# A change to a kernel

A Trainium2 kernel in Tile. Each change is traced through the code before it is run; then its result is given, and at the end why.

## The inputs

From the reference program:

~~~python
kernel_name = 'mk_conv_preact_d2_conv_nhwc96_8543c6'
~~~

The reference program's inputs, by name, type and shape:

~~~text
x: float32 [16, 64, 64, 96]
L0_conv_W1: float32 [384, 96]
L0_conv_b1: float32 [384]
L0_conv_W2: float32 [96, 384]
L0_conv_b2: float32 [96]
L0_conv_coef: float32 [384, 3]
L1_conv_in_proj_w: float32 [384, 96]
L1_conv_conv_w: float32 [192, 1, 3, 3]
L1_conv_conv_b: float32 [192]
L1_conv_x_proj_weight: float32 [4, 38, 192]
L1_conv_dt_projs_weight: float32 [4, 192, 6]
L1_conv_dt_projs_bias: float32 [4, 192]
L1_conv_A_logs: float32 [768, 16]
L1_conv_Ds: float32 [768]
L1_conv_out_norm_w: float32 [192]
L1_conv_out_norm_b: float32 [192]
L1_conv_out_proj_w: float32 [96, 192]
~~~

## The kernel

This version passes the check below. Parts that the changes do not touch are left out, as marked.

~~~python
from contextlib import ExitStack
import numpy as np
import concourse.bass as bass
import concourse.tile as tile
from concourse import mybir
from concourse._compat import with_exitstack
F32 = mybir.dt.float32
AF = mybir.ActivationFunctionType
ALU = mybir.AluOpType
AX = mybir.AxisListType
PSUM = bass.MemoryType.PSUM
C = 96
HW = 64
L = HW * HW
UPS = 100
PP = 25
PG = 5
HB = 3
DI = 2 * C
NS = 16
ND = 4
RANK = 6
T = 1024
NT = L // T
NQ = 4
QT = T // NQ
TB = 512
GEPS = 1e-5
NEPS = 1e-5
BOTH = "natural_log_exp_and_others"
WAIT = -1
VEC = -2
LIGHT = -3
@with_exitstack
def tile_two_blocks(
    ctx: ExitStack, tc: tile.TileContext,
    x, xc, w1, w1t, b1, w2t, b2, coef, inpt, convw, convb, xpt, dtw, alog, dsk, onw, onb, opt,
    up, down, fold, ident, gmask, pmat, bumps, out,
):
    nc = tc.nc
    B = x.shape[0]
    const = ctx.enter_context(tc.tile_pool(name="const", bufs=1))
    dram = ctx.enter_context(tc.tile_pool(name="dram", bufs=2, space=bass.MemoryType.DRAM))
    dimg = ctx.enter_context(tc.tile_pool(name="dimg", bufs=3, space=bass.MemoryType.DRAM))
    def load(src, name):
        t = const.tile(list(src.shape), F32, name=name)
        nc.sync.dma_start(out=t, in_=src)
        return t
    w1t_s = load(w1t, "w1t_s")
    b1_s = load(b1, "b1_s")
# ... lines 51 to 61 left out
    zwt_s = const.tile([C, DI], F32, name="zwt_s")
    nc.sync.dma_start(out=zwt_s, in_=inpt[:, DI:2 * DI])
    half_s = const.tile([128, 128], F32, name="half_s")
    nc.vector.tensor_scalar(half_s, ident_s, 0.5, None, ALU.mult)
    nc.vector.tensor_scalar(dtw_s, dtw_s, 0.5, None, ALU.mult)
    one_s = const.tile([128, 1], F32, name="one_s")
    nc.gpsimd.memset(one_s, 1.0)
    eps_g = const.tile([128, 1], F32, name="eps_g")
    nc.gpsimd.memset(eps_g, GEPS)
    eps_n = const.tile([128, 1], F32, name="eps_n")
    nc.gpsimd.memset(eps_n, NEPS)
    mean_s = const.tile([128, C], F32, name="mean_s")
    nc.gpsimd.memset(mean_s, 1.0 / DI)
    w2c_s = const.tile([128, HB, C], F32, name="w2c_s")
    mt_s = const.tile([C, C], F32, name="mt_s")
    cb_s = const.tile([C, 1], F32, name="cb_s")
    wtap_s = const.tile([C, 9, DI], F32, name="wtap_s")
    pd_s = const.tile([128, 2, DI], F32, name="pd_s")
    ow_s = const.tile([128, 2, C], F32, name="ow_s")
    ob_s = const.tile([128, 2, C], F32, name="ob_s")
    ro_s = const.tile([128, C], F32, name="ro_s")
    with tc.tile_pool(name="setup", bufs=1) as sp, tc.tile_pool(name="setup_ps", bufs=1, space=PSUM) as spp:
        w1_r = sp.tile([128, HB, C], F32, name="w1_r")
        nc.sync.dma_start(out=w1_r, in_=w1)
        w2_r = sp.tile([128, HB, C], F32, name="w2_r")
        nc.sync.dma_start(out=w2_r, in_=w2t)
        cf = sp.tile([128, HB, 3], F32, name="cf")
        nc.sync.dma_start(out=cf, in_=coef)
        b2_r = sp.tile([C, 1], F32, name="b2_r")
        nc.sync.dma_start(out=b2_r, in_=b2)
        w2c1 = sp.tile([128, HB, C], F32, name="w2c1")
        cv = sp.tile([128, HB], F32, name="cv")
# ... lines 94 to 99 left out
        m_ps = spp.tile([C, C], F32, name="m_ps")
# ... lines 101 to 103 left out
        cb_ps = spp.tile([C, 1], F32, name="cb_ps")
# ... lines 105 to 107 left out
        inx = sp.tile([C, DI], F32, name="inx")
        nc.sync.dma_start(out=inx, in_=inpt[:, 0:DI])
        cw = sp.tile([C, 9, DI], F32, name="cw")
# ... lines 111 to 115 left out
        dsk_r = sp.tile([128, 2, ND], F32, name="dsk_r")
        nc.sync.dma_start(out=dsk_r, in_=dsk)
        dsum = sp.tile([128, 2], F32, name="dsum")
        nc.vector.tensor_reduce(dsum, dsk_r, AX.X, ALU.add)
        nc.vector.memset(dsum[0:64, 1:2], 1.0)
        on_r = sp.tile([128, 2, 2], F32, name="on_r")
        nc.sync.dma_start(out=on_r[:, :, 0], in_=onw)
        nc.sync.dma_start(out=on_r[:, :, 1], in_=onb)
        op_r = sp.tile([128, 2, C], F32, name="op_r")
# ... lines 125 to 134 left out
    b16 = ctx.enter_context(tc.tile_pool(name="b16", bufs=1))
    b18 = ctx.enter_context(tc.tile_pool(name="b18", bufs=1))
    b2p = ctx.enter_context(tc.tile_pool(name="b2", bufs=12))
    small = ctx.enter_context(tc.tile_pool(name="small", bufs=1))
    lin = const.tile([C, C], F32, name="lin")
    banks = []
    def bank(shape, name):
        return banks[-1].tile(shape, F32, name=name, tag="bank")
    def piece(shape, name):
        return b2p.tile(shape, F32, name=name, tag="piece")
    def parts(out, in_, n=4):
        step = L // n
        for i in range(n):
            nc.sync.dma_start(out=out[:, step * i:step * i + step], in_=in_[:, step * i:step * i + step])
    def norm(xt, s=None):
        if s is None:
            s = small.tile([C, 8], F32, name="gs")
            for t in range(8):
                junk = piece([C, TB], "junk")
                nc.scalar.activation(junk, xt[:, TB * t:TB * t + TB], AF.Identity, accum_out=s[:, t:t + 1])
                if t < 7:
                    yield LIGHT
        m_ps = bank([C, 8], "m_ps")
        nc.tensor.matmul(m_ps, lhsT=gmask_s, rhs=s, start=True, stop=True)
        yield
        junk8 = small.tile([C, 8], F32, name="junk8")
        nmean = small.tile([C, 1], F32, name="nmean")
        nc.scalar.activation(junk8, m_ps, AF.Identity, scale=-1.0, accum_out=nmean)
        s2 = small.tile([C, 8], F32, name="gs2")
        for t in range(8):
            junk = piece([C, TB], "junk")
            nc.scalar.activation(
                junk, xt[:, TB * t:TB * t + TB], AF.Square, bias=nmean, accum_out=s2[:, t:t + 1]
            )
            if t < 7:
                yield LIGHT
        v_ps = bank([C, 8], "v_ps")
        nc.tensor.matmul(v_ps, lhsT=gmask_s, rhs=s2, start=True, stop=True)
        yield
        var = small.tile([C, 1], F32, name="var")
        nc.scalar.activation(junk8, v_ps, AF.Identity, accum_out=var)
        rg = small.tile([C, 1], F32, name="rg")
        nc.scalar.activation(var, var, AF.Ln, bias=eps_g[0:C])
        nc.scalar.activation(rg, var, AF.Exp, scale=-0.5)
        nb = small.tile([C, 1], F32, name="nb")
        nc.scalar.activation(nb, nmean, AF.Identity, scale=rg)
        return rg, nb
    def front(mi):
        x_h = x[mi]
        made = image[mi] = {
            "xs": dimg.tile([3, 128, L], F32, name="xs_d"),
            "z": dimg.tile([DI, L], F32, name="z_d"),
            "x1": dimg.tile([C, L], F32, name="x1_d"),
        }
        xt = b16.tile([C, L], F32, name="xt", tag="b16")
        parts(xt, xc[mi])
        for _ in range(2):
# ... lines 192 to 198 left out
        shift = small.tile([C, 1], F32, name="shift")
        nc.vector.tensor_add(shift, k_ps, cb_s)
        nc.vector.tensor_add(lin, lin_ps, ident_s[0:C, 0:C])
        s_d = dram.tile([UPS, HW, C], F32, name="s_d")
        def fetch_x(cg):
            xr = []
            for i in range(2):
                t = piece([128, 8, HW], "xr")
                for a in range(2):
                    c0 = 48 * a + 16 * cg + 8 * i
                    nc.sync.dma_start(out=t[64 * a:64 * a + 64], in_=x_h[:, c0:c0 + 8, :])
                xr.append(t)
            return xr
        def widen(t1, g):
            ps = bank([C, PG, UPS], "xu_ps")
            for p in range(PG):
                nc.tensor.matmul(
                    ps[:, p, :], lhsT=t1[:, PG * g + p, :], rhs=up_s[0:HW, :], start=True, stop=True
                )
            return ps
        def normed(ps):
            xu = piece([C, PG, UPS], "xu")
            nc.scalar.activation(xu, ps, AF.Identity, scale=rg, bias=nb)
            return xu
        t2 = []
        def narrow():
            d_ps = bank([128, PG * C], "d_ps")
            for a in range(2):
                nc.tensor.matmul(
                    d_ps[64 * a:64 * a + 64], lhsT=down_s, rhs=t2[a].rearrange("q p c -> q (p c)"),
                    start=True, stop=True, skip_group_check=True,
                )
            t2.clear()
            return d_ps
        def stow(sd, row):
            for a in range(2):
                nc.sync.dma_start(
                    out=s_d[row + PG * a:row + PG * a + PG].rearrange("p j c -> j p c"),
                    in_=sd[64 * a:64 * a + 64].rearrange("j (p c) -> j p c", c=C),
                )
        def keep_o(o_ps):
            t2.append(piece([UPS, PG, C], "t2"))
            nc.scalar.copy(t2[-1], o_ps)
        u_ps, o_ps, d_ps, rows = None, None, None, []
        def empty(p0):
            nonlocal u_ps, o_ps, d_ps
            if u_ps is not None:
                for cg, ps in u_ps:
                    for a in range(2):
                        c0 = 48 * a + 16 * cg
                        nc.scalar.copy(t1[:, :, c0:c0 + 16], ps[a].rearrange("w c p -> w p c"))
            if o_ps is not None:
                t2.append(piece([UPS, PG, C], "t2"))
                nc.scalar.copy(t2[-1], o_ps)
            if d_ps is not None:
                sd = piece([128, PG * C], "sd")
                nc.scalar.copy(sd, d_ps)
                stow(sd, rows.pop(0))
            u_ps = o_ps = d_ps = None
        asked = [fetch_x(0), fetch_x(1)]
        yield
        for p0 in range(0, UPS, PP):
            t1 = b18.tile([HW, PP, C], F32, name="t1", tag="b18")
            for cg in range(3):
                empty(p0)
                xr = asked.pop(0)
                u_ps = [(cg, [bank([HW, 16, PP], "u_ps") for _ in range(2)])]
                for k in range(16):
# ... lines 267 to 279 left out
            for g in range(PP // PG):
# ... lines 281 to 283 left out
                def grow(j):
                    h_ps.append(bank([128, PG * UPS], "h_ps"))
                    nc.tensor.matmul(
                        h_ps[j], lhsT=w1t_s[:, 128 * j:128 * (j + 1)],
                        rhs=xu.rearrange("c p q -> c (p q)"), start=True, stop=True,
                    )
                def square(j):
                    hsq.append(piece([128, PG * UPS], "hsq"))
                    nc.scalar.activation(hsq[j], h_ps[j], AF.Square, bias=b1_s[:, j:j + 1])
# ... lines 293 to 299 left out
                if more:
                    xu_ps = widen(t1, g + 1)
                elif p0 + PP < UPS:
                    asked += [fetch_x(0), fetch_x(1)]
                yield
# ... lines 305 to 308 left out
                for p in range(PG):
                    for j in range(HB):
# ... lines 311 to 313 left out
                        )
                if len(t2) == 2:
                    rows.append(row - 2 * PG)
                    d_ps = narrow()
                yield
        empty(p0)
        rows.append(row - PG)
        d_ps = narrow()
        yield
        empty(p0)
        def fetch_s(first, n):
            t = b18.tile([UPS, n, C], F32, name="s", tag="b18")
            for k in range(0, n, 8):
                nc.sync.dma_start(out=t[:, k:k + 8, :], in_=s_d[:, first + k:first + k + 8, :])
            return t, first
        JS = 40
        yield
        s, s_first = fetch_s(0, JS)
        for _ in range(2):
            yield
        x1 = xt
        x1v = x1.rearrange("c (h w) -> c h w", w=HW)
        sums = small.tile([C, 8], F32, name="gs")
        done = {}
        def put(j0):
            nc.scalar.activation(
                x1v[:, :, j0:j0 + 8], done.pop(j0).rearrange("c w h -> c h w"), AF.Identity, bias=shift,
                accum_out=sums[:, j0 // 8:j0 // 8 + 1],
            )
        for j0 in range(0, HW, 8):
# ... lines 344 to 350 left out
            nc.tensor.matmul(
                done[j0].rearrange("c w h -> c h w"), lhsT=lin, rhs=x1v[:, :, j0:j0 + 8], start=True, stop=False,
                skip_group_check=True,
            )
            for j in range(8):
                nc.tensor.matmul(
                    done[j0][:, j, :], lhsT=s[:, j0 + j - s_first, :], rhs=down_s, start=False, stop=True,
                    skip_group_check=True,
                )
            yield LIGHT
        for j0 in sorted(done):
            put(j0)
        parts(made["x1"], x1)
        rg, nb = yield from norm(x1, sums)
        xgp = b18.tile([C, HW + 2, HW + 2], F32, name="xgp", tag="b18")
        for edge in (xgp[:, 0, :], xgp[:, HW + 1, :], xgp[:, 1:HW + 1, 0], xgp[:, 1:HW + 1, HW + 1]):
            nc.vector.memset(edge, 0.0)
        for t in range(8):
            nc.scalar.activation(
                xgp[:, 8 * t + 1:8 * t + 9, 1:HW + 1],
                x1[:, TB * t:TB * t + TB].rearrange("c (h w) -> c h w", w=HW), AF.Identity, scale=rg, bias=nb,
            )
            yield LIGHT
        for i, n, tiles, both in ((1, 64, 4, 4), (0, 128, 8, 0)):
            col = b16.tile([128, tiles * TB], F32, name="col", tag="b16")
            halves = [(n * k, t0) for k, t0 in enumerate((0, both)[:128 // n])]
            turned = None
            def turn(t, row, z):
                nc.scalar.copy(
                    col.rearrange("c (w h) -> c w h", w=HW)[:, :, 8 * t:8 * t + 8],
                    row.rearrange("c (h w) -> c w h", w=HW),
                )
                for p, t0 in halves:
                    cols = slice(TB * (t + t0), TB * (t + t0) + TB)
                    nc.sync.dma_start(out=made["xs"][2 * i, 0:n, cols], in_=row[p:p + n])
                    nc.sync.dma_start(out=made["z"][128 * i:128 * i + n, cols], in_=z[p:p + n])
            for t in range(tiles):
                c_ps = bank([128, 8, HW], "c_ps")
                if turned is not None:
                    turn(*turned)
                for tap in range(9):
                    dy, dx = divmod(tap, 3)
                    for p, t0 in halves:
                        h0 = 8 * (t + t0) + dy
                        nc.tensor.matmul(
                            c_ps[p:p + n], lhsT=wtap_s[:, tap, 128 * i:128 * i + n],
                            rhs=xgp[:, h0:h0 + 8, dx:dx + HW], start=(tap == 0), stop=(tap == 8),
                            skip_group_check=True,
                        )
                    if tap in (3, 6):
                        yield
                z_ps = bank([128, 8, HW], "z_ps")
                for p, t0 in halves:
                    h0 = 8 * (t + t0) + 1
                    nc.tensor.matmul(
                        z_ps[p:p + n], lhsT=zwt_s[:, 128 * i:128 * i + n], rhs=xgp[:, h0:h0 + 8, 1:HW + 1],
                        start=True, stop=True, skip_group_check=True,
                    )
                yield WAIT
                row, z = piece([128, TB], "row"), piece([128, TB], "z")
                nc.scalar.activation(row, c_ps.rearrange("c h w -> c (h w)"), AF.Silu, bias=convb_s[:, i:i + 1])
                nc.scalar.activation(z, z_ps.rearrange("c h w -> c (h w)"), AF.Silu)
                nc.scalar.preload_act_table_set(BOTH)
                turned = t, row, z
                yield
            turn(*turned)
            if i == 0:
                parts(made["xs"][1], col)
            else:
                for p, t0 in halves:
                    to = made["xs"][2, 64:128, :].rearrange("c (w h) -> c w h", h=HW)
                    for w0 in range(0, HW, 16):
                        nc.sync.dma_start(
                            out=to[:, w0:w0 + 16, 8 * t0:8 * t0 + 32],
                            in_=col[p:p + n].rearrange("c (w h) -> c w h", w=HW)[:, w0:w0 + 16, :],
                        )
    def finish(mi):
        y_d, xs_d, z_d, x1_d = (image[mi][k] for k in ("y", "xs", "z", "x1"))
        ycol = [b18.tile([128, L], F32, name="ycol0", tag="b18"), b16.tile([64, L], F32, name="ycol1", tag="b16")]
        parts(ycol[0], y_d[1, 0:128, :])
        parts(ycol[1], y_d[1, 128:DI, :], 2)
        def fetch_y(t):
            cols = slice(TB * t, TB * t + TB)
            y0, u0, yu = piece([128, TB], "y0"), piece([128, TB], "u0"), piece([128, TB], "yu")
            nc.sync.dma_start(out=y0, in_=y_d[0, 0:128, cols])
            nc.sync.dma_start(out=u0, in_=xs_d[0, :, cols])
            nc.sync.dma_start(out=yu[0:64], in_=y_d[0, 128:DI, cols])
            nc.sync.dma_start(out=yu[64:128], in_=xs_d[2, 0:64, cols])
            return y0, u0, yu
        def centre(t, ob, n):
            oc = slice(128 * ob, 128 * ob + n)
            y_ps = bank([n, 8, HW], "yc")
            y0, u0, yu = into
            for i, (w, of) in enumerate(((pmat_s[:, 0, oc], y0), (pd_s[:, 0, oc], u0), (pd_s[:, 1, oc], yu))):
                nc.tensor.matmul(
                    y_ps, lhsT=w, rhs=of.rearrange("c (h w) -> c h w", w=HW), start=(i == 0), stop=False
                )
            for i in range(2):
                nc.tensor.matmul(
                    y_ps.rearrange("c h w -> c w h"), lhsT=pmat_s[0:128 if i == 0 else 64, i, oc],
                    rhs=ycol[i].rearrange("c (w h) -> c w h", h=HW)[:, :, 8 * t:8 * t + 8],
                    start=False, stop=(i == 1),
                )
            return y_ps.rearrange("c h w -> c (h w)")
        def squared(yc, n):
            sq = piece([128, TB], "sq")
            nc.scalar.activation(sq[0:n], yc, AF.Square)
            return sq
        def scaled(yc, z, n):
            yz = piece([n, TB], "yz")
            nc.vector.tensor_mul(yz, yc, z)
            return yz
        def rooted(o_ps, r, z0, zx, rx):
            nc.vector.tensor_mul(rx[0:C], o_ps, r)
            e_ps = bank([C, TB], "oe_ps")
            for i, (w, of) in enumerate(((ob_s[:, 0, :], z0), (ob_s[:, 1, :], zx), (ro_s, rx))):
                nc.tensor.matmul(e_ps, lhsT=w, rhs=of, start=(i == 0), stop=(i == 2))
            return e_ps
        into, left, e_ps = fetch_y(0), None, None
        for _ in range(3):
            yield
        for t in range(9):
            yc0 = centre(t, 0, 128) if t < 8 else None
            yield VEC
            if left is not None:
                e_ps = rooted(*left)
            if t == 8:
                yield
            else:
                cols = slice(TB * t, TB * t + TB)
                z0, zx, rx = piece([128, TB], "z0"), piece([128, TB], "zx"), piece([128, TB], "rx")
                nc.sync.dma_start(out=z0, in_=z_d[0:128, cols])
                nc.sync.dma_start(out=zx[0:64], in_=z_d[128:DI, cols])
                nc.sync.dma_start(out=zx[64:128], in_=x1_d[0:64, cols])
                nc.sync.dma_start(out=rx[C:128], in_=x1_d[64:C, cols])
                yield
                sq0 = squared(yc0, 128)
            if e_ps is not None:
                o = piece([C, TB], "o")
                nc.scalar.copy(o, e_ps)
                nc.sync.dma_start(out=out[mi, :, TB * t - TB:TB * t], in_=o)
            if t == 8:
                break
            yield VEC
            yz0 = scaled(yc0, z0, 128)
            yc1 = centre(t, 1, 64)
            yield
            sq1 = squared(yc1, 64)
            yield VEC
            yz1 = scaled(yc1, zx[0:64], 64)
            v_ps = bank([C, TB], "v_ps")
            nc.tensor.matmul(v_ps, lhsT=mean_s, rhs=sq0, start=True, stop=False)
            nc.tensor.matmul(v_ps, lhsT=mean_s[0:64], rhs=sq1[0:64], start=False, stop=True)
            if t < 7:
                into = fetch_y(t + 1)
            yield
            r = sq0[0:C]
            nc.scalar.activation(r, v_ps, AF.Ln, bias=eps_n[0:C])
            nc.scalar.activation(r, r, AF.Exp, scale=-0.5)
            o_ps = bank([C, TB], "o_ps")
            for i, (yz, n) in enumerate(((yz0, 128), (yz1, 64))):
                nc.tensor.matmul(o_ps, lhsT=ow_s[0:n, i, :], rhs=yz, start=(i == 0), stop=(i == 1))
            left = o_ps, r, z0, zx, rx
            yield
            if t % 2:
                yield
    blocks = [(0, 0, 0), (0, 2, 0), (2, 0, 0), (2, 2, 1), (1, 0, 1), (1, 2, 1)]
    once = [(0, lc) for lc in range(NT)] + [(1, lc) for lc in range(NT - 1, -1, -1)]
    steps = [(mi,) + st for mi in range(B) for st in once]
    image = {}
    def scan():
        with ExitStack() as es:
            pj = es.enter_context(tc.tile_pool(name="sc_pj", bufs=1))
            up_ = es.enter_context(tc.tile_pool(name="sc_u", bufs=4))
            prp = es.enter_context(tc.tile_pool(name="sc_pr", bufs=2))
            cp = es.enter_context(tc.tile_pool(name="sc_bc", bufs=5))
            p3 = es.enter_context(tc.tile_pool(name="sc_3", bufs=4))
            p4 = es.enter_context(tc.tile_pool(name="sc_4", bufs=4))
            po = es.enter_context(tc.tile_pool(name="sc_o", bufs=2))
            p2 = es.enter_context(tc.tile_pool(name="sc_2", bufs=2))
            yp = es.enter_context(tc.tile_pool(name="sc_y", bufs=1))
            stp = es.enter_context(tc.tile_pool(name="sc_st", bufs=2))
            dctx = es.enter_context(tc.tile_pool(name="dctx", bufs=3, space=bass.MemoryType.DRAM))
            tasks = [(v, t) for v in (0, 2, 1) for t in (0, TB)]
            def open_step(st):
                ctxs[st].update(
                    rows=dctx.tile([2, 2 * NS, T], F32, name="rows"),
                    delta=[dctx.tile([128, T], F32, name=f"delta_d{v}") for v in range(3)],
                    dtu=[dctx.tile([128, T], F32, name=f"dtu_d{v}") for v in range(3)],
                    pr={},
                )
            def fetch_u(st, v, t):
                mi, _, lc = steps[st]
                uv = up_.tile([128, TB], F32, name="u")
                nc.sync.dma_start(out=uv, in_=image[mi]["xs"][v, :, lc * T + t:lc * T + t + TB])
                return uv
            def mix(st, us, ps):
                pair = steps[st][1]
                pp = ps.tile([128, TB], F32, name="pp", tag="g")
                for v in range(3):
                    nc.tensor.matmul(pp, lhsT=xpt_s[:, pair, v, :], rhs=us[v], start=(v == 0), stop=(v == 2))
                return pp
            def mixed(st, t, pp):
                pr = prp.tile([128, TB], F32, name="pr")
                nc.scalar.activation(pr, pp, AF.Identity, bias=bumps_s)
                for r in range(2):
                    nc.sync.dma_start(
                        out=ctxs[st]["rows"][r, :, t:t + TB], in_=pr[64 * r:64 * r + 2 * NS, :]
                    )
                ctxs[st]["pr"][t] = pr
            def task(st, k, ps, make):
                v, t = tasks[k]
                ctx, pair = ctxs[st], steps[st][1]
                u = fetch_u(st, v, t)
                s = ps.tile([128, TB], F32, name="s", tag="g")
                nc.tensor.matmul(
                    s, lhsT=dtw_s[:, pair, v, :], rhs=ctx["pr"][t], start=True, stop=False, skip_group_check=True
                )
                yield
# ... lines 570 to 579 left out
                for by, of in ((half_s, m), (ident_s, w), (ident_s, e), (ident_s, d)):
                    nc.tensor.matmul(s, lhsT=by, rhs=of, start=False, stop=(of is d), skip_group_check=True)
                for _ in range(5):
                    yield
                dtu, delta = make("dtu"), make("delta")
                nc.vector.tensor_mul(dtu, s, u)
                nc.scalar.copy(delta, s)
                yield
                nc.sync.dma_start(out=ctx["dtu"][v][:, t:t + TB], in_=dtu)
                nc.sync.dma_start(out=ctx["delta"][v][:, t:t + TB], in_=delta)
            def near(name):
                return pj.tile([128, TB], F32, name=name)
            def all_work(mi_of):
                chain = [(st + (k > 5), k % 6) for st in range(len(steps)) for k in (3, 4, 5, 6, 7, 8)]
                current = task(*chain[0], gps, near)
                next(current)
                for b in range(len(chain)):
                    mine, bi = divmod(b, len(blocks))
                    more = mine + 1 < len(steps)
                    for p in range(3 * NQ):
                        if current is not None:
                            next(current, None)
                        if more and bi in (2, 3):
                            if p == 3:
                                if bi == 2:
                                    if steps[mine + 1][0] > mi_of():
                                        ahead_gen.drain()
                                    open_step(mine + 1)
                                us = [fetch_u(mine + 1, v, TB * (bi - 2)) for v in range(3)]
                            elif p == 10:
                                pp = mix(mine + 1, us, gps)
                            elif p == 11:
                                mixed(mine + 1, TB * (bi - 2), pp)
                        if p == 11:
                            current = None
                            if b + 1 < len(chain) and chain[b + 1][0] < len(steps):
                                current = task(*chain[b + 1], gps, near)
                                next(current)
                        yield
            def spread(out, what, ctx, bi, e):
                v, s0, r = blocks[bi]
                nc.sync.dma_start(
                    out=out,
                    in_=ctx[what][v][32 * (s0 + e):32 * (s0 + e) + 32, :].unsqueeze(1).to_broadcast([32, NQ, T]),
                )
            def fetch_dtu(ctx, bi):
                t = p2.tile([128, 2, T], F32, name="dtu")
                for e in range(2):
                    spread(t[:, e, :], "dtu", ctx, bi, e)
                return t
            def fetch_delta(ctx, bi, e):
                t = p3.tile([128, T], F32, name="delta")
                spread(t, "delta", ctx, bi, e)
                return t
            def fetch_bc(ctx, r, j, what):
                t = cp.tile([128, T], F32, name="bt" if what == 0 else "ct")
                first = NS * what + NQ * j
                nc.sync.dma_start(
                    out=t, in_=ctx["rows"][r, first:first + NQ, :].unsqueeze(0).to_broadcast([32, NQ, T])
                )
                return t
            ypart = {}
            def fetch_y0(lc, bi):
                y0 = yp.tile([128, 2 * QT], F32, name="y0")
                nc.sync.dma_start(out=y0, in_=ypart[lc, bi])
                return y0
# ... lines 646 to 650 left out
            far_w = b18.tile([128, 6, TB], F32, name="far_w", tag="b18")
            far = {k: far_w[:, i, :] for i, k in enumerate(("e", "d", "m", "w", "dtu", "delta"))}
            def begin(t, ps):
                us = [fetch_u(0, v, t) for v in range(3)]
                yield
                pp = mix(0, us, ps)
                yield
                mixed(0, t, pp)
                yield
                yield from task(0, t // TB, ps, far.get if t else near)
                if t == 0:
                    yield from task(0, 2, ps, near)
            open_step(0)
            with tc.tile_pool(name="side_ps", bufs=4, space=PSUM) as side:
# ... lines 665 to 676 left out
            banks.append(es.enter_context(tc.tile_pool(name="b_ps", bufs=2, space=PSUM)))
            aps = es.enter_context(tc.tile_pool(name="sc_aps", bufs=1, space=PSUM))
            yps = es.enter_context(tc.tile_pool(name="sc_yps", bufs=1, space=PSUM))
            gps = es.enter_context(tc.tile_pool(name="sc_gps", bufs=1, space=PSUM))
            y0s, states, ys = {}, [None] * len(blocks), {}
            def group(n, e):
                st, bi, _ = units[n]
                v, s0, r = blocks[bi]
                return 2 * steps[st][1] + r, s0 + e if v < 2 else 4 + e
            das, bs, odds = {}, {}, {}
            def decay(n, e):
                k, g = group(n, e)
                da = aps.tile([128, T], F32, name="da", tag=f"da{e}")
                nc.scalar.activation(da, deltas[n // NQ, e], AF.Exp, scale=a_s[:, k, g, units[n][2]:units[n][2] + 1])
                das[n, e] = da
            def drive(n):
                b = p4.tile([128, 2, T], F32, name="b")
                bt = bc[0, blocks[units[n][1]][2], units[n][2]]
                nc.gpsimd.tensor_mul(b, dtus[n // NQ], bt.unsqueeze(1).to_broadcast([128, 2, T]))
                bs[n] = b
            def recur(n, e, out):
                st, bi, j = units[n]
                pair = steps[st][1]
                da, b = das.pop((n, e)), bs[n][:, e, :]
                before = 0.0 if st % NT == 0 else states[bi][0][:, e, j:j + 1]
                if pair == 0:
                    nc.vector.tensor_tensor_scan(out, da, b, before, ALU.mult, ALU.add)
                else:
                    nc.vector.tensor_tensor_scan(out[:, ::-1], da[:, ::-1], b[:, ::-1], before, ALU.mult, ALU.add)
            def keep(n, e, h, copy):
                st, bi, j = units[n]
                if st % NT < NT - 1:
                    end = h[:, T - 1:T] if steps[st][1] == 0 else h[:, 0:1]
                    copy(states[bi][1][:, e, j:j + 1], end)
            def read_out(n):
                st, bi, j = units[n]
                _, pair, lc = steps[st]
                if j == 0:
                    ys[n // NQ] = yps.tile([128, 2, QT], F32, name="y")
                y = ys[n // NQ]
                if j == 0 and pair == 1:
                    nc.tensor.matmul(
                        y.rearrange("p e t -> p (e t)"), lhsT=ident_s, rhs=y0s.pop((lc, bi)), start=True,
                        stop=False, skip_group_check=True,
                    )
                b = bs.pop(n)
                weighed = b[:, 0, :], odds.pop(n, b[:, 1, :])
                for e in range(2):
                    for q in range(NQ):
                        nc.tensor.matmul(
                            y[32 * q:32 * q + 32, e, :], lhsT=fold_s, rhs=weighed[e][:, QT * q:QT * q + QT],
                            start=(pair == 0 and j == 0 and e == 0), stop=(j == NQ - 1), skip_group_check=True,
                        )
            def store(n):
                st, bi, _ = units[n]
                mi, pair, lc = steps[st]
                v, s0, r = blocks[bi]
                yt = yp.tile([128, 2, QT], F32, name="yt")
                nc.scalar.copy(yt, ys.pop(n // NQ))
                yield
                if pair == 0:
                    part = dram.tile([128, 2 * QT], F32, name="part", tag=f"part{lc}_{bi}")
                    ypart[lc, bi] = part
                    nc.sync.dma_start(out=part, in_=yt.rearrange("p e t -> p (e t)"))
                else:
                    g = s0 if v < 2 else 4
                    for q in range(NQ):
                        first = T * lc + QT * q
                        nc.sync.dma_start(
                            out=image[mi]["y"][r, 32 * g:32 * g + 64, first:first + QT].rearrange(
                                "(e c) t -> c e t", e=2
                            ),
                            in_=yt[32 * q:32 * q + 32, :, :],
                        )
            class Background:
                def __init__(self, gen):
                    self.gen, self.said, self.n = gen, None, 0
                def step(self):
                    self.said = next(self.gen, 0)
                    self.n += 1
                    if self.said == 0:
                        self.gen = None
                def at(self, position):
                    if self.gen is None:
                        return
                    if position == 2:
                        if self.said == LIGHT:
                            self.step()
                        if self.gen is not None and self.said != VEC and (self.said != WAIT or j == NQ - 2):
                            self.step()
                    elif self.said == (VEC, LIGHT)[position]:
                        self.step()
                def drain(self):
                    while self.gen is not None:
                        self.step()
            ahead_gen = behind_gen = Background(None)
            work = None
            def slot(position):
                back = ahead_gen if ahead_gen.gen is not None else behind_gen
                next(work, None)
                back.at(position)
            last = len(units) - 1
            work = all_work(lambda: mi)
            for n in range(2):
                drive(n)
            for e in range(2):
                decay(0, e)
            storing = None
            for n, (st, bi, j) in enumerate(units):
                mi, pair, lc = steps[st]
                v, s0, r = blocks[bi]
                m = n // NQ
                if n % per_image == 0:
                    image[mi]["y"] = dram.tile([2, DI, L], F32, name="y_d")
                    behind_gen.drain()
                    ahead_gen = behind_gen = Background(None)
                    if mi + 1 < B:
                        ahead_gen = Background(front(mi + 1))
                elif n % per_image == 2 and mi > 0:
                    behind_gen = Background(finish(mi - 1))
                if j == 0:
                    new = stp.tile([128, 2, NQ], F32, name="new", tag=f"st{bi}")
                    states[bi] = (states[bi][1] if states[bi] else None, new)
                if j == 0:
                    ahead = None
                    if bi + 1 < len(blocks):
                        ahead = ctxs[st], bi + 1
                    elif n + NQ <= last:
                        ahead = ctxs[st + 1], 0
                    if ahead:
                        dtus[m + 1] = fetch_dtu(*ahead)
                elif j < 3 and ahead:
                    deltas[m + 1, 2 - j] = fetch_delta(*ahead, 2 - j)
                odd_here = j == NQ - 1
                h = das[n, 1] if odd_here else bs[n][:, 1, :]
                recur(n, 1, h)
                if not odd_here:
                    decay(n + 1, 1)
                slot(0)
                if odd_here:
                    nc.vector.tensor_mul(bs[n][:, 1, :], h, bc[1, r, j])
                    keep(n, 1, h, nc.scalar.copy)
                    if n < last:
                        decay(n + 1, 1)
                if storing is not None:
                    next(storing, 0)
                    storing = None
                if not odd_here:
                    odds[n] = po.tile([128, T], F32, name="odd")
                    nc.gpsimd.tensor_mul(odds[n], h, bc[1, r, j])
                if n + 2 <= last:
                    drive(n + 2)
                states_of_odd, h = h, das[n, 0]
                recur(n, 0, h)
                if not odd_here:
                    keep(n, 1, states_of_odd, nc.vector.tensor_copy)
                if n >= 1 and j == 0:
                    storing = store(n - 1)
                    next(storing)
                slot(1)
                nc.vector.tensor_mul(bs[n][:, 0, :], h, bc[1, r, j])
                keep(n, 0, h, nc.scalar.copy)
                if n < last:
                    decay(n + 1, 0)
                read_out(n)
                slot(2)
                if j == NQ - 1 and n < last and steps[units[n + 1][0]][1] == 1:
                    st2, bi2, _ = units[n + 1]
                    y0s[steps[st2][2], bi2] = fetch_y0(steps[st2][2], bi2)
                at = n % per_step
                for what in range(2):
                    ahead_j = at - (2 * NQ - 1 + what)
                    if 0 <= ahead_j < NQ:
                        bc[what, 1, ahead_j] = fetch_bc(ctxs[st], 1, ahead_j, what)
                    ahead_j = at - (5 * NQ - 1 + what)
                    if 0 <= ahead_j < NQ and st + 1 < len(steps):
                        bc[what, 0, ahead_j] = fetch_bc(ctxs[st + 1], 0, ahead_j, what)
            for _ in store(last):
                pass
            behind_gen.drain()
            banks.pop()
    with tc.manual_schedule():
        with tc.tile_pool(name="first_ps", bufs=8, space=PSUM) as pool:
            banks.append(pool)
            for _ in front(0):
                pass
            banks.pop()
        scan()
        with tc.tile_pool(name="last_ps", bufs=8, space=PSUM) as pool:
            banks.append(pool)
            for _ in finish(B - 1):
                pass
            banks.pop()
def _rows(edge):
    p, j = np.arange(UPS)[:, None], np.arange(HW)[None, :]
    k = np.arange(1, HW // 2 + 1)
    weight = np.where(k == HW // 2, edge, 1.0)
    at = (p * HW - j * UPS) % (UPS * HW)
    return 1.0 + 2.0 * np.cos(2 * np.pi * ((at[:, :, None] * k) % (UPS * HW)) / (UPS * HW)) @ weight
def _constants():
    up = _rows(1.0) / HW
# ... lines 878 to 882 left out
    made = {
        "up": np.concatenate([up.T, up.T]),
        "down": down,
        "fold": p128[:, None] // NQ == c32[None, :],
        "ident": np.eye(128),
        "gmask": (c[:, None] // 3 == c[None, :] // 3) / (3.0 * L),
# ... lines 889 to 892 left out
def _blocks(a):
    return np.stack([a[0:128], np.concatenate([a[128:], a[128:]])], axis=1)
# ... lines 895 to 903 left out
        steps = np.concatenate([i["L1_conv_dt_projs_weight"][k].T, i["L1_conv_dt_projs_bias"][k][None, :]])
        at = slice(o + 2 * NS, o + 2 * NS + RANK + 1)
# ... lines 906 to 931 left out
def kernel(**inputs):
# ... lines 933 to 935 left out
    B = arrays["x"].shape[0]
    nc = bacc.Bacc("TRN2", target_bir_lowering=False, num_devices=1, dynamic_dma_scratch_size=1024)
    args = {
        k: nc.dram_tensor(f"in_{k}", a.shape, mybir.dt.from_np(a.dtype), kind="ExternalInput").ap()
        for k, a in arrays.items()
    }
    args["out"] = nc.dram_tensor("out_0", (B, C, L), F32, kind="ExternalOutput").ap()
# ... lines 943 to 948 left out
~~~

## The check

Each version is built for the chip and then run in the instruction-level simulator with its race detector on. The run must end, and the outputs must be finite and agree with the reference within bounds. A version can fail by a data race, a semaphore race, a deadlock, NaN or inf, wrong values, a read of memory that it has not written, or a refusal by the build. The simulator fills memory that was never written with NaN and refuses most reads of bytes that still belong to an earlier tile. Tile gives a tile its slot at its first write; tiles of one tag take their slots in the order in which the code first writes them, while other ready work may be reordered; a deadlock over slots is found when the kernel is built. The race detector takes semaphore waits and drains, with what follows from them, as order. Queue order serves between TensorE's matmuls and transposes, except in the row-tile case below; on another engine it does not order a compute instruction's write after an earlier compute instruction's read, whatever the distance. It also counts as data races, when nothing orders them, two engines on one PSUM bank and 32-partition quadrant, reads included; two matmuls from different row tiles of one tiling mode into one bank and quadrant; and two Pool instructions in which different Q7 cores both read or both write the same 16 partitions, the cores being counted from each operand's start partition. A wait on an engine's compute instruction covers its earlier compute instructions. Most reads of SBUF or PSUM bytes last written under another tensor's name are refused, padding included.

## Change 1, to the kernel above

~~~diff
--- before.py
+++ after.py
@@ -31,6 +31,7 @@
 WAIT = -1
 VEC = -2
 LIGHT = -3
+FILL = -4
 @with_exitstack
 def tile_two_blocks(
     ctx: ExitStack, tc: tile.TileContext,
@@ -138,14 +139,24 @@
     small = ctx.enter_context(tc.tile_pool(name="small", bufs=1))
     lin = const.tile([C, C], F32, name="lin")
     banks = []
+    put_off, beating = [], []
+    def later(*args, **kwargs):
+        if beating:
+            put_off.append((args, kwargs))
+        else:
+            nc.sync.dma_start(*args, **kwargs)
+    def send(kept=0):
+        while len(put_off) > kept:
+            args, kwargs = put_off.pop(0)
+            nc.sync.dma_start(*args, **kwargs)
     def bank(shape, name):
         return banks[-1].tile(shape, F32, name=name, tag="bank")
     def piece(shape, name):
         return b2p.tile(shape, F32, name=name, tag="piece")
-    def parts(out, in_, n=4):
+    def parts(out, in_, n=4, start=nc.sync.dma_start):
         step = L // n
         for i in range(n):
-            nc.sync.dma_start(out=out[:, step * i:step * i + step], in_=in_[:, step * i:step * i + step])
+            start(out=out[:, step * i:step * i + step], in_=in_[:, step * i:step * i + step])
     def norm(xt, s=None):
         if s is None:
             s = small.tile([C, 8], F32, name="gs")
@@ -232,7 +243,7 @@
             return d_ps
         def stow(sd, row):
             for a in range(2):
-                nc.sync.dma_start(
+                later(
                     out=s_d[row + PG * a:row + PG * a + PG].rearrange("p j c -> j p c"),
                     in_=sd[64 * a:64 * a + 64].rearrange("j (p c) -> j p c", c=C),
                 )
@@ -328,6 +339,7 @@
             return t, first
         JS = 40
         yield
+        send()
         s, s_first = fetch_s(0, JS)
         for _ in range(2):
             yield
@@ -360,7 +372,7 @@
             yield LIGHT
         for j0 in sorted(done):
             put(j0)
-        parts(made["x1"], x1)
+        parts(made["x1"], x1, start=later)
         rg, nb = yield from norm(x1, sums)
         xgp = b18.tile([C, HW + 2, HW + 2], F32, name="xgp", tag="b18")
         for edge in (xgp[:, 0, :], xgp[:, HW + 1, :], xgp[:, 1:HW + 1, 0], xgp[:, 1:HW + 1, HW + 1]):
@@ -397,7 +409,7 @@
                             rhs=xgp[:, h0:h0 + 8, dx:dx + HW], start=(tap == 0), stop=(tap == 8),
                             skip_group_check=True,
                         )
-                    if tap in (3, 6):
+                    if tap in (3, 7):
                         yield
                 z_ps = bank([128, 8, HW], "z_ps")
                 for p, t0 in halves:
@@ -415,18 +427,19 @@
                 yield
             turn(*turned)
             if i == 0:
-                parts(made["xs"][1], col)
+                parts(made["xs"][1], col, start=later)
             else:
                 for p, t0 in halves:
                     to = made["xs"][2, 64:128, :].rearrange("c (w h) -> c w h", h=HW)
                     for w0 in range(0, HW, 16):
-                        nc.sync.dma_start(
+                        later(
                             out=to[:, w0:w0 + 16, 8 * t0:8 * t0 + 32],
                             in_=col[p:p + n].rearrange("c (w h) -> c w h", w=HW)[:, w0:w0 + 16, :],
                         )
     def finish(mi):
         y_d, xs_d, z_d, x1_d = (image[mi][k] for k in ("y", "xs", "z", "x1"))
         ycol = [b18.tile([128, L], F32, name="ycol0", tag="b18"), b16.tile([64, L], F32, name="ycol1", tag="b16")]
+        send()
         parts(ycol[0], y_d[1, 0:128, :])
         parts(ycol[1], y_d[1, 128:DI, :], 2)
         def fetch_y(t):
@@ -466,43 +479,47 @@
             for i, (w, of) in enumerate(((ob_s[:, 0, :], z0), (ob_s[:, 1, :], zx), (ro_s, rx))):
                 nc.tensor.matmul(e_ps, lhsT=w, rhs=of, start=(i == 0), stop=(i == 2))
             return e_ps
+        def fetch_z(t):
+            cols = slice(TB * t, TB * t + TB)
+            z0, zx, rx = piece([128, TB], "z0"), piece([128, TB], "zx"), piece([128, TB], "rx")
+            nc.sync.dma_start(out=z0, in_=z_d[0:128, cols])
+            nc.sync.dma_start(out=zx[0:64], in_=z_d[128:DI, cols])
+            nc.sync.dma_start(out=zx[64:128], in_=x1_d[0:64, cols])
+            nc.sync.dma_start(out=rx[C:128], in_=x1_d[64:C, cols])
+            return z0, zx, rx
         into, left, e_ps = fetch_y(0), None, None
-        for _ in range(3):
+        for _ in range(2):
             yield
         for t in range(9):
-            yc0 = centre(t, 0, 128) if t < 8 else None
-            yield VEC
             if left is not None:
+                yield FILL
                 e_ps = rooted(*left)
-            if t == 8:
-                yield
-            else:
-                cols = slice(TB * t, TB * t + TB)
-                z0, zx, rx = piece([128, TB], "z0"), piece([128, TB], "zx"), piece([128, TB], "rx")
-                nc.sync.dma_start(out=z0, in_=z_d[0:128, cols])
-                nc.sync.dma_start(out=zx[0:64], in_=z_d[128:DI, cols])
-                nc.sync.dma_start(out=zx[64:128], in_=x1_d[0:64, cols])
-                nc.sync.dma_start(out=rx[C:128], in_=x1_d[64:C, cols])
-                yield
-                sq0 = squared(yc0, 128)
+                yield
+            if t < 8:
+                yc0 = centre(t, 0, 128)
+                z0, zx, rx = fetch_z(t)
+            yield
             if e_ps is not None:
                 o = piece([C, TB], "o")
                 nc.scalar.copy(o, e_ps)
-                nc.sync.dma_start(out=out[mi, :, TB * t - TB:TB * t], in_=o)
+                later(out=out[mi, :, TB * t - TB:TB * t], in_=o)
             if t == 8:
                 break
+            if t % 2 == 0:
+                yield
+            sq0 = squared(yc0, 128)
+            yc1 = centre(t, 1, 64)
             yield VEC
             yz0 = scaled(yc0, z0, 128)
-            yc1 = centre(t, 1, 64)
             yield
             sq1 = squared(yc1, 64)
-            yield VEC
-            yz1 = scaled(yc1, zx[0:64], 64)
             v_ps = bank([C, TB], "v_ps")
             nc.tensor.matmul(v_ps, lhsT=mean_s, rhs=sq0, start=True, stop=False)
             nc.tensor.matmul(v_ps, lhsT=mean_s[0:64], rhs=sq1[0:64], start=False, stop=True)
             if t < 7:
                 into = fetch_y(t + 1)
+            yield VEC
+            yz1 = scaled(yc1, zx[0:64], 64)
             yield
             r = sq0[0:C]
             nc.scalar.activation(r, v_ps, AF.Ln, bias=eps_n[0:C])
@@ -511,9 +528,6 @@
             for i, (yz, n) in enumerate(((yz0, 128), (yz1, 64))):
                 nc.tensor.matmul(o_ps, lhsT=ow_s[0:n, i, :], rhs=yz, start=(i == 0), stop=(i == 1))
             left = o_ps, r, z0, zx, rx
-            yield
-            if t % 2:
-                yield
     blocks = [(0, 0, 0), (0, 2, 0), (2, 0, 0), (2, 2, 1), (1, 0, 1), (1, 2, 1)]
     once = [(0, lc) for lc in range(NT)] + [(1, lc) for lc in range(NT - 1, -1, -1)]
     steps = [(mi,) + st for mi in range(B) for st in once]
@@ -554,7 +568,7 @@
                 pr = prp.tile([128, TB], F32, name="pr")
                 nc.scalar.activation(pr, pp, AF.Identity, bias=bumps_s)
                 for r in range(2):
-                    nc.sync.dma_start(
+                    later(
                         out=ctxs[st]["rows"][r, :, t:t + TB], in_=pr[64 * r:64 * r + 2 * NS, :]
                     )
                 ctxs[st]["pr"][t] = pr
@@ -584,6 +598,7 @@
                 dtu, delta = make("dtu"), make("delta")
                 nc.vector.tensor_mul(dtu, s, u)
                 nc.scalar.copy(delta, s)
+                yield
                 yield
                 nc.sync.dma_start(out=ctx["dtu"][v][:, t:t + TB], in_=dtu)
                 nc.sync.dma_start(out=ctx["delta"][v][:, t:t + TB], in_=delta)
@@ -604,6 +619,7 @@
                                 if bi == 2:
                                     if steps[mine + 1][0] > mi_of():
                                         ahead_gen.drain()
+                                        send()
                                     open_step(mine + 1)
                                 us = [fetch_u(mine + 1, v, TB * (bi - 2)) for v in range(3)]
                             elif p == 10:
@@ -762,9 +778,9 @@
                     if position == 2:
                         if self.said == LIGHT:
                             self.step()
-                        if self.gen is not None and self.said != VEC and (self.said != WAIT or j == NQ - 2):
+                        if self.gen is not None and self.said not in (VEC, FILL) and (self.said != WAIT or j == NQ - 2):
                             self.step()
-                    elif self.said == (VEC, LIGHT)[position]:
+                    elif self.said == (VEC, FILL)[position] or (self.said == LIGHT and position == 1 and j >= 2):
                         self.step()
                 def drain(self):
                     while self.gen is not None:
@@ -782,6 +798,7 @@
             for e in range(2):
                 decay(0, e)
             storing = None
+            beating.append(True)
             for n, (st, bi, j) in enumerate(units):
                 mi, pair, lc = steps[st]
                 v, s0, r = blocks[bi]
@@ -789,6 +806,7 @@
                 if n % per_image == 0:
                     image[mi]["y"] = dram.tile([2, DI, L], F32, name="y_d")
                     behind_gen.drain()
+                    send()
                     ahead_gen = behind_gen = Background(None)
                     if mi + 1 < B:
                         ahead_gen = Background(front(mi + 1))
@@ -839,9 +857,13 @@
                 if n < last:
                     decay(n + 1, 0)
                 read_out(n)
+                due = list(put_off)
                 slot(2)
-                if j == NQ - 1 and n < last and steps[units[n + 1][0]][1] == 1:
-                    st2, bi2, _ = units[n + 1]
+                for one in due:
+                    if put_off and put_off[0] is one:
+                        send(len(put_off) - 1)
+                if j == 1 and n + 3 <= last and steps[units[n + 3][0]][1] == 1:
+                    st2, bi2, _ = units[n + 3]
                     y0s[steps[st2][2], bi2] = fetch_y0(steps[st2][2], bi2)
                 at = n % per_step
                 for what in range(2):
@@ -851,6 +873,8 @@
                     ahead_j = at - (5 * NQ - 1 + what)
                     if 0 <= ahead_j < NQ and st + 1 < len(steps):
                         bc[what, 0, ahead_j] = fetch_bc(ctxs[st + 1], 0, ahead_j, what)
+            send()
+            beating.clear()
             for _ in store(last):
                 pass
             behind_gen.drain()
~~~

### Trace

1. Hunks in order.
 - `FILL = -4`: a new token.
 - `later`, `send`, `put_off`, `beating`: a Python list of deferred SP DMAs. `parts` gains `start`.
 - `stow` (writes `s_d` from the piece `sd`) is deferred, with `send()` before `fetch_s`.
 - Writes of `made["x1"]`, `made["xs"][1]` and half of `xs[2]` (from `x1` and `col`, tag b16, one buffer) are deferred.
 - The conv yield moves from tap 6 to tap 7.
 - `finish`: `send()` before the `ycol` loads; `fetch_z`; the order of tag "bank" (2 buffers in the scan) and tag "piece" (12) changes; `o` is deferred.
 - `mixed`: the writes of `rows` from `pr` (2 buffers) are deferred.
 - `task`: one more yield before the DMAs of `dtu` and `delta`.
 - `ahead_gen.drain()` is followed by `send()`; `at` handles FILL and restricts LIGHT; the unit loop sends `due` after `slot(2)`.
 - `fetch_y0` moves from j = 3 to j = 1. `send()` and `beating.clear()` come at the end.

2. How long is a DMA held? `due = list(put_off)` is taken before `slot(2)`, and each entry of `due` still at the head leaves through `send(len(put_off) - 1)`, which pops one. A deferral made in slot 0 or 1 of unit n leaves at the end of n; one made in `slot(2)` leaves after `slot(2)` of n+1. If a `send()` inside the slot emptied the list, the `is one` test fails and nothing is sent twice. Before `beating.append(True)`, `later` issues at once, so `front(0)` and `begin` behave as before.

3. Is a DRAM tile read in the code before its deferred write is issued? That would leave Tile no write to order against.
 - `rows`: `p` equals 3j + position, so `mixed` at p = 11 falls in slot 2 of j = 3. Block 2 gives unit 11 of the step, sent in unit 12; block 3 gives unit 15, sent in 16. The first reader is `ahead_j = at - (5 * NQ - 1 + what)`, at unit 19; the r = 1 rows are read from unit 7 of the next step. Closed.
 - `s_d`: the last `stow` comes in the last `empty(p0)`; one yield later `send()` stands directly before `fetch_s`. Later `fetch_s` calls follow it.
 - `xs`: the first reader of the next image is `fetch_u(mine + 1, ...)` in block 2, p = 3, behind `ahead_gen.drain()` and `send()`. The chain's first task of the next step is created at p = 11 of block 2, later still.
 - `x1`: read by `fetch_z` in `finish`, which starts with `send()`.

4. Is a deferred source overwritten, or does a new tile wait for a slot whose last reader is not yet issued?
 - `xs[2]` from the first `col` (i = 1): the next `col` is first written by `turn` at t = 1 of i = 0. The step holding these copies runs to the tap 3 yield; the tap 7, WAIT and final yields come before that `turn`. None and WAIT are taken in slot 2 only, so the write falls about four units later and the send one unit later. Closed.
 - `x1`: the next b16 tile is `col`, after a whole `norm` and eight LIGHT steps; nothing rewrites `x1` between.
 - `xs[1]` from the last `col`: the next b16 write is `ycol1`, behind the `send()` in `finish`.
 - `pr`: two buffers; the next `pr` comes four units later.
 - `sd`: at most the rest of its step and one more step pass. Those contain about one group: `xu`, three `hsq`, four `xr`, one `t2`, about nine pieces against twelve buffers. Part of that loop is left out.

5. What about a drain, which runs many steps with no send? For `ahead_gen.drain()` to trap `col`, about eight conv tiles, roughly 32 units, would have to remain at unit 177 of the 192 in an image. LIGHT is now slower (slot 1 only for j >= 2), costing a few units. The front's full yield count is left out. For `behind_gen.drain()` in the middle of the run, `o` would be held over twelve pieces only if more than one t remained, and only with three or more images. The last image's drain runs after `beating.clear()`, where `later` issues directly. No printed line brings this about.

6. Banks in `finish`, two slots, tiles in order of first write.
 - `e_ps`(t-1): its predecessors are `v_ps`, read by the Ln, and `o_ps`, live; `v_ps`'s slot is free.
 - `yc0`: takes `o_ps`'s slot, read by `tensor_mul(rx[0:C], o_ps, r)` in `rooted` just before.
 - `yc1`: takes `e_ps`'s slot; `nc.scalar.copy(o, e_ps)` precedes it.
 - `v_ps`: takes `yc0`'s slot; `sq0` and `yz0` have both read it.
 - `o_ps`: takes `yc1`'s slot; `sq1` and the moved `yz1` have read it.
 t = 0 skips `rooted`; t = 8 runs `rooted`, copies and breaks. No tile waits on a later reader. Each tile fills a bank of its own; Tile orders the Scalar and Vector reads of `yc0`, the access the Trainium skill's PSUM page makes an error when two engines share a bank and quadrant.

7. Pieces per t, in order: z0, zx, rx, o, sq0, yz0, sq1, y0, u0, yu, yz1, eleven. `z0`, `zx`, `rx` and `sq0` live until `rooted` of t+1, which precedes the next `fetch_z`; at most ten newer pieces exist by then. `y0` is last read by `centre(t + 1, 1)`, after u0, yu, yz1, z0, zx, rx, o and sq0: eight. The deferred `o` is followed by at most sq0, yz0, sq1, y0, u0, yu before its send: six. `into` is replaced only after both `centre` calls of t. `rx` is complete: rows 0 to 95 from `rooted`, 96 to 127 from the DMA.

8. Do the tokens stall? FILL is taken in position 1 through `(VEC, FILL)[position]` and excluded in position 2; VEC is taken in position 0. LIGHT still advances in position 2 of every unit. `drain` ignores tokens. No generator sticks.

9. Does the extra yield in `task` lose the DMAs? A task gets one `next` at creation and twelve in its block, then `current = None`. With U yields in the left-out lines, the DMAs are issued at p = U + 7, so U must be at most 4. Those lines are left out and U cannot be formed. The readers of `s` (tag g, one buffer) stay at p = U + 5; the move affects only the DMAs, and `fetch_dtu` comes at j = 0 of a later block. Nothing printed decides against it.

10. `fetch_y0` at j = 1: n+3 is j = 0 of the next block. The `y0` of the current block was read by `read_out` at j = 0, earlier in code, so the single slot is released. Is `ypart` stored? The tightest key is (3, 5): its block ends at the last pair 0 step, its store finishes at j = 1 of the next step, and the fetch is in block 4. (3, 0) is stored in block 1 and fetched in block 5 of the same step. Both closed.

11. Operands: no new engine or memory combination; every deferred DMA remains HWDGE from SP. No tile is added, so no space sum is needed. The final `send()` before `beating.clear()` leaves nothing behind.

12. The riskiest new access is the deferred read of `col` in its one-buffer tag, closed by the four-step distance to `turn` and the `send()` at the head of `finish`. What remains is the unseen yield count in `task` and the drain lengths. The forecast is a pass.

Verdict before the run: it passes the check (chance of passing: 77 in 100).

### Result

The version passed the check. It also gave the right result on a Trainium2 chip.

## Why change 1 passed

A near version deadlocked:

~~~text
DeadlockException: Deadlock detected!
Tile ycol1_17187 (needed by I-17192, InstDMACopy from kernel.py::159) is waiting for a slot of tag 'b16' of pool 'b16' (bufs=1); all of that tag's slots are held by col_15918.
If the tiles on a line above must be live at the same time, raise bufs= for their tag or give some of them another tag.
  line 966, in kernel: with tile.TileContext(nc) as tc:
~~~

From that version to this one:

~~~diff
--- before.py
+++ after.py
@@ -440,4 +440,5 @@
         y_d, xs_d, z_d, x1_d = (image[mi][k] for k in ("y", "xs", "z", "x1"))
         ycol = [b18.tile([128, L], F32, name="ycol0", tag="b18"), b16.tile([64, L], F32, name="ycol1", tag="b16")]
+        send()
         parts(ycol[0], y_d[1, 0:128, :])
         parts(ycol[1], y_d[1, 128:DI, :], 2)
~~~

The weak place is the deferred copy of `col` into `made["xs"][1]`. `front` queues it, from the i = 0 `col`, in its last step. When that step runs in a unit's `slot(2)`, `due` was listed before it, so the copies leave only after the next unit's `slot(2)`. A fresh `finish` has `said` None, which only position 2 takes, so its first step can run inside that next `slot(2)`, ahead of the copies.

That step loads `ycol1`, tag `b16` in pool `b16` with `bufs=1`, whose slot `col` still holds. The added `send()` stands before `parts(ycol[0], ...)`, so the reads of `col` are issued before the first write of `ycol1`.

The near version lacks only that line, and its build stopped with `ycol1_17187` waiting and `col_15918` holding the slot: the message names both tiles. That the front ended in this way in an ordinary slot is likely. A `finish` waiting behind a running front needs at least three images; `x` has 16.

From the check's text and the message: a slot is given at the first write; under `tc.manual_schedule()`, in a one-buffer tag, an earlier tile whose last read comes later in the code on the same engine blocks it. The near version gave no program, so nothing of it reached a chip.

The trace in hindsight. The forecast was right. Step 4 decided it: "the next b16 write is `ycol1`, behind the `send()` in `finish`", and step 12 names that line again. The near version's message confirms both the pair and the line. Step 4 did not work out that the copies would otherwise miss the `slot(2)` in which `finish` starts.

One clause of step 4 is too narrow: with three or more images, the `b16` write after the last `col` of `front(1)` is `xt` of `front(2)`, not `ycol1`, and the `send()` after `behind_gen.drain()` covers it. Recounted: eleven pieces per t, unit 177 for the drain, p = U + 7 for the task's DMAs.

Step 9 rested on the left-out yields of `task`; the pass makes U at most 4 likely. Step 4's count for `sd` rested on a loop that is partly left out, and step 5 on the unseen length of `front`; the pass shows that neither deadlocks for this build.

To carry over. When a change defers DMAs that read a tile from a one-buffer tag, find the next first write of that tag, in another generator too, and check that the deferred reads are issued before it in the code, given when the queue is flushed within a slot.
